# A change to a kernel

A Trainium2 kernel in raw Bass. Each change is traced through the code before it is run; then its result is given, and at the end why.

## The inputs

From the reference program:

~~~python
kernel_name = 'mk_lm_tower_d2_tok_ids256_r4_230e69'
~~~

The reference program's inputs, by name, type and shape:

~~~text
x: int32 [2, 1024]
L0_tok_W: float32 [50257, 64]
L0_attn_Wq: float32 [64, 64]
L0_attn_Wkv: float32 [128, 64]
L0_attn_Wproj: float32 [64, 64]
L0_attn_bproj: float32 [64]
L0_ffn_ln1_w: float32 [64]
L0_ffn_ln2_w: float32 [64]
L0_ffn_wq: float32 [64, 64]
L0_ffn_wk: float32 [32, 64]
L0_ffn_wv: float32 [32, 64]
L0_ffn_wo: float32 [64, 64]
L0_ffn_router_w: float32 [8, 64]
L0_ffn_w1: float32 [8, 170, 64]
L0_ffn_w2: float32 [8, 64, 170]
L0_ffn_w3: float32 [8, 170, 64]
L1_attn_u_w: float32 [192, 64]
L1_attn_u_b: float32 [192]
L1_attn_v_w: float32 [192, 64]
L1_attn_v_b: float32 [192]
L1_attn_o_w: float32 [64, 192]
L1_attn_o_b: float32 [64]
L1_attn_t_w: float32 [64, 64]
L1_attn_t_b: float32 [64]
L1_attn_pos_w: float32 [8, 1]
L1_attn_pos_b: float32 [8]
L1_attn_rpe_lw: float32 [3, 8, 8]
L1_attn_rpe_lb: float32 [3, 8]
L1_attn_out_w: float32 [192, 8]
L1_attn_out_b: float32 [192]
L1_ffn_weight: float32 [64, 64]
L1_ffn_bias: float32 [64]
~~~

## The kernel

This version passes the check below. Parts that the changes do not touch are left out, as marked.

~~~python
from contextlib import ExitStack
import numpy as np
import concourse.bass as bass
from concourse import mybir
F32 = mybir.dt.float32
F32R = mybir.dt.float32r
BF16 = mybir.dt.bfloat16
I32 = mybir.dt.int32
ALU = mybir.AluOpType
ACT = mybir.ActivationFunctionType
AXX = mybir.AxisListType.X
P = 128
B, N, C = 2, 1024, 64
NT = N // P
# ... lines 15 to 21 left out
LAYERS = 3
# ... lines 23 to 142 left out
def spread(v, dim, n):
    v = v.unsqueeze(dim)
    shape = list(v.shape)
    shape[dim] = n
    return v.broadcast_to(shape)
def build(nc, idx, emb, pe, wpack, rpack, epack, ident, bfc, rope, tm, tu, tk, out):
    with ExitStack() as ctx:
# ... lines 150 to 162 left out
        h = sb("h", [P, NT, B, C])
        xc = sb("xc", [P, NT, B, C])
        sq = sb("sq", [P, NT, B, C])
        x1 = sb("x1", [P, NT, B, C])
        xT = sb("xT", [P, N])
        st = sb("st", [P, 12, NT * B])
# ... lines 169 to 211 left out
        zacc = (xc[:].rearrange("p j b c -> p (j b c)"), sq[:].rearrange("p j b c -> p (j b c)"))
# ... lines 213 to 233 left out
        pe_s, va1, kf1, qf1, qr, kr_, gt, rh, geo = plan(
            share, ([NT, C], F32), ([NT, 132], F32), ([NT, B, C], F32), ([N], F32), ([N], F32), ([N], F32),
# ... lines 236 to 246 left out
        dve_chain, act_chain, pool_chain = sem("dve_chain"), sem("act_chain"), sem("pool_chain")
        names = {}
        def S(name):
            if name not in names:
                names[name] = sem(name)
            return names[name]
# ... lines 253 to 256 left out
        def _(sp):
# ... lines 258 to 267 left out
            for b in range(B):
                sp.dma_start(kst[MROW:KROWS, b * NKV:b * NKV + NKV].rearrange("p g t -> p (g t)").rearrange("p (n t) -> p n t", t=P),
                             spread(bfc[0:65:32, at:at + P], 1, NKV * N // P)).then_inc(ld_ones, 16)
# ... lines 271 to 318 left out
            for a in range(2):
                sp.wait_ge(S("final%d" % a), 1)
                sp.dma_start(out[:, a * 512:(a + 1) * 512],
                             sq[:, 4 * a:4 * a + 4].rearrange("p j b c -> p (j b c)")).then_inc(S("stored"), 16)
            sp.wait_ge(S("stored"), 32)
        @block.gpsimd
        def _(pool):
            def step(ins):
                chain[0] += 1
                ins.then_inc(pool_chain, 1)
                pool.wait_ge(pool_chain, chain[0])
            chain = [0]
            pool.wait_ge(ld_idx, 16)
            for j in range(NT):
                for b in range(B):
                    n = j * B + b
                    nc.gpsimd.indirect_dma_start(
                        xc[:, j, b, :], None, emb,
# ... lines 337 to 343 left out
            nc.gpsimd.tensor_tensor(h[:].rearrange("p j b c -> p j (b c)"), h[:].rearrange("p j b c -> p j (b c)"),
                                    spread(W("bproj"), 1, NT), ALU.add).then_inc(S("constants"), 1)
# ... lines 346 to 351 left out
            def duplicate(n):
                pcs, (first, end, by), value = ((pieces_q0, Q_SLOTS[0], 1), (pieces_k, K_SLOTS[0], 2), (pieces_q1, Q_SLOTS[0], 5))[n]
                pool.wait_ge(S("rounded"), value)
                nc.gpsimd.tensor_copy(pcs[:, first + by:end:by], spread(pcs[:, first], 1, 2)).then_inc(S("copies"), 1)
# ... lines 356 to 359 left out
            pool.wait_ge(S("n2"), 3)
            nc.gpsimd.tensor_tensor(x1[:].rearrange("p j b c -> p (j b) c"), xc[:].rearrange("p j b c -> p (j b) c"),
                                    spread(st[:, 4], 2, C), ALU.mult).then_inc(S("copies"), 1)
            def late_constants():
# ... lines 364 to 368 left out
                left = xc[0:96].rearrange("p j b c -> p (j b c)")[:, 0:2 * D1].rearrange("p (x c) -> p x c", x=2)
# ... lines 370 to 412 left out
            def of_token(k, a):
                return spread(st[:, k, 8 * a:8 * a + 8], 2, NE)
# ... lines 415 to 443 left out
            PT(st[:, 3, 0:8], st[:, 2, 0:8], halves[:], ALU.pow).then_inc(S("roots"), 1)
            for t in range(4):
                b, hf = t % 2, 1 - t // 2
                for pr in range(NPAIR):
# ... lines 448 to 457 left out
                    if n == 2 * NPAIR + 2:
                        pool.wait_ge(S("mean_squares"), 6)
                        PT(st[:, 3, 8:16], st[:, 2, 8:16], halves[:], ALU.pow).then_inc(S("roots"), 1)
# ... lines 461 to 483 left out
            nc.gpsimd.tensor_tensor(st[:, 3, 0:8], st[:, 1, 0:8], halves[:], ALU.pow).then_inc(S("t3_root"), 1)
            rows = lambda t, a: t[:, 4 * a:4 * a + 4].rearrange("p j b c -> p j (b c)")
            def biased(a):
                nc.gpsimd.tensor_tensor(rows(x1, a), rows(h, a), spread(W("b4"), 1, 4), ALU.add).then_inc(S("h_biased"), 1)
# ... lines 488 to 491 left out
            nc.gpsimd.tensor_tensor(st[:, 3, 0:8], st[:, 2, 0:8], halves[:], ALU.pow).then_inc(S("h_std"), 1)
# ... lines 493 to 496 left out
            nc.gpsimd.tensor_tensor(rows(sq, 0), rows(xc, 0), rows(x1, 0), ALU.add).then_inc(S("final0"), 1)
        @block.tensor
        def _(pe):
# ... lines 500 to 519 left out
            for i in range(LAYERS + 1):
                pe.wait_ge(S("r_sq"), i + 1)
                mm(ps[:, 0, 0:2 * P], RP("ones"), rh[:, 1]).then_inc(S("r_ss"), 1)
                if i < LAYERS:
                    pe.wait_ge(S("r_act"), i + 1)
                    mm(ps[:, 1, 0:2 * P], RP("l%d" % i), rh[:, 3]).then_inc(S("r_lin"), 1)
            pe.wait_ge(S("r_act"), LAYERS + 1)
            nc.tensor.transpose(ps[:, 7, 0:P], rh[:, 3, 0:P], idt[:])
            nc.tensor.transpose(ps[:, 7, P:2 * P], rh[:, 3, P:2 * P], idt[:]).then_inc(S("r_T"), 1)
# ... lines 529 to 531 left out
            transposes(sq, 2, S("n1"), S("T1"))
# ... lines 533 to 559 left out
            transposes(sq, 4, S("attn1"), S("T1b"))
# ... lines 561 to 580 left out
            transposes(sq, 2, S("n2"), S("T2"))
# ... lines 582 to 620 left out
            def score_rows(m, n):
# ... lines 622 to 629 left out
                if part == 1:
                    o = ps[:, bank, 0:len(heads) * wd].rearrange("p (h t) -> p h t", t=wd)[:, :, wd - P:wd]
                    ins = mm(o, ident_b, spread(mask_ts, 1, len(heads)), start=False, stop=True)
# ... lines 633 to 681 left out
            def token_transposes(c):
# ... lines 683 to 685 left out
                for j in range(4):
                    ins = nc.tensor.transpose(ps[:, bank, j * P:(j + 1) * P], sq[:, 4 * c + j].rearrange("p b c -> p (b c)"), idt[:])
# ... lines 688 to 821 left out
            def third_transposes(a, bank):
                pe.wait_ge(S("n3"), 2 - a)
                for j in range(4):
                    ins = nc.tensor.transpose(ps[:, bank, j * P:(j + 1) * P], x1[:, 4 * a + j].rearrange("p b c -> p (b c)"), idt[:])
# ... lines 826 to 912 left out
                    for c in range(3):
                        ins = nc.tensor.transpose(ps[:, 4 + n % 2, c * P:(c + 1) * P],
                                                  y3[:, n % 2, c * P:(c + 1) * P], idt[:])
                    ins.then_inc(S("yTp"), 1)
            def output_projection(blk, k):
                n = 4 * blk + 2 * k
                pe.wait_ge(S("yT3"), n + 2)
                for c in range(3):
                    ins = mm(ps[:, O3_BANKS[blk][k], 2 * k * P:2 * k * P + 2 * P], W("o3", c * P, (c + 1) * P), yT3[:, n:n + 2, c, :],
                             start=(c == 0), stop=(c == 2))
                ins.then_inc(S("o3"), 1)
            def residual_projection(a):
                pe.wait_ge(S("d3"), 4 * (a + 1))
                for j in range(4):
                    ins = mm(ps[:, a, j * P:(j + 1) * P], tmp[:, (4 * a + j) * P:(4 * a + j + 1) * P], W("t3"))
                ins.then_inc(S("t3"), 1)
            def last_projection(a):
                pe.wait_ge(S("h_centred"), a + 1)
                for j in range(4):
                    ins = nc.tensor.transpose(ps[:, 2 + a, j * P:(j + 1) * P], xc[:, 4 * a + j].rearrange("p b c -> p (b c)"), idt[:])
                ins.then_inc(S("T4"), 1)
                pe.wait_ge(S("xT4"), a + 1)
                for j in range(4 * a, 4 * a + 4):
                    ins = mm(ps[:, 4 + a, (j % 4) * P:(j % 4 + 1) * P], xT[:, j * P:(j + 1) * P], W("w4"))
                ins.then_inc(S("o4"), 1)
            def inverse(unit, kt):
                blk, u = unit // NU, unit % NU
                if kt == 0:
                    if unit < 2:
                        pe.wait_ge(S("prd"), 2 * (10 + unit))
                    else:
                        pe.wait_ge(S("inv_read"), unit - 1)
                pe.wait_ge(S("spectra%d" % blk), kt + 1)
                for s in range(2):
                    ins = mm(ps[:, 2 * (unit % 2) + s, 0:384], tk_s[:, s, kt, u * P:(u + 1) * P],
                             osp[:, blk * NK + kt, s], start=(kt == 0), stop=(kt == NK - 1))
                if kt == NK - 1:
                    ins.then_inc(S("inv"), 1)
            for unit, kt in FIRST_INVERSES:
                inverse(unit, kt)
            for unit in (2, 3):
                for kt in range(NK):
                    inverse(unit, kt)
                    if (unit, kt) == (2, 0):
                        back_transposes(0)
                    if (unit, kt) == (2, 2):
                        back_transposes(1)
                    if (unit, kt) == (3, 0):
                        back_transposes(2)
                    if (unit, kt) == (3, 1):
                        residual_projection(0)
                if unit == 2:
                    pe.wait_ge(S("uv_silu"), 2 * NT)
                    output_projection(0, 0)
                    output_projection(0, 1)
            output_projection(1, 0)
            back_transposes(NB * NU - 1)
            output_projection(1, 1)
            residual_projection(1)
            last_projection(0)
            keep_warm(10, 7)
            last_projection(1)
        @block.scalar
        def _(act):
            chain = [0]
            def step(ins):
                chain[0] += 1
                ins.then_inc(act_chain, 1)
                act.wait_ge(act_chain, chain[0])
            def evac(bank, done_wait, value, out_sem, scale=None):
                act.wait_ge(done_wait, value)
                if scale is None:
                    nc.scalar.copy(xT[:, 0:512], ps[:, bank]).then_inc(out_sem, 1)
                else:
                    nc.scalar.activation(xT[:, 0:512], ps[:, bank], ACT.Copy, scale=scale).then_inc(out_sem, 1)
            def squares(i, src):
                for a in range(2):
                    act.wait_ge(S("centred"), 2 * (i - 1 - (i > 2)) + a + 1)
                    nc.scalar.activation(sq[:, 4 * a:4 * a + 4], src[:, 4 * a:4 * a + 4], ACT.Square).then_inc(S("squared"), 1)
            loads = [0]
# ... lines 993 to 998 stand in the diff
                lo, hi = SLICES[a]
                act.wait_ge(S("first_centred"), a + 1)
                nc.scalar.activation(sq[:, lo:hi], xc[:, lo:hi], ACT.Square).then_inc(S("first_squared"), 1)
            act.wait_ge(ld_rp, 16)
            nc.scalar.activation(rh[:, 0], RP("lag"), ACT.Identity, scale=RP("pw"), bias=RP("pb")).then_inc(S("r_h"), 1)
            for i in range(LAYERS + 1):
                act.wait_ge(S("r_ss"), i + 1)
                if i >= 1:
                    act.wait_ge(S("r_scale"), i)
                nc.scalar.activation(rh[:, 2], ps[:, 0, 0:2 * P], ACT.Sqrt, scale=1.0 / R).then_inc(S("r_rms"), 1)
            for a in range(len(SLICES)):
                first_squares(a)
            act.wait_ge(S("mean_squares"), NORMS["var1"])
            nc.scalar.activation(st[:, 3], st[:, 2], ACT.Sqrt).then_inc(S("roots"), 1)
            evac(2, S("T1"), 1, S("xT1_lo"))
            next_function(ACT.Exp)
            for a in range(2):
                act.wait_ge(S("kmin"), a + 1)
                nc.scalar.activation(kf1[:, 4 * a:4 * a + 4], kf1[:, 4 * a:4 * a + 4], ACT.Exp).then_inc(S("kexp"), 1)
            for a in range(2):
                act.wait_ge(S("kv1"), a + 3)
                nc.scalar.copy(va1[:, 4 * a:4 * a + 4, 0:P], ps[:, 2 + a].rearrange("p (j x) -> p j x", j=4)).then_inc(S("va1"), 1)
            for c in range(2):
                act.wait_ge(S("qmin"), c + 1)
                nc.scalar.activation(qf1[:, c * 512:(c + 1) * 512], tmp[:, c * 512:(c + 1) * 512], ACT.Exp).then_inc(S("qexp"), 1)
            next_function(ACT.Sqrt)
            evac(4, S("T1b"), 1, S("xT1b_lo"))
            def squares_of(i, a):
                act.wait_ge(S("centred"), 2 * (i - 1 - (i > 2)) + a + 1)
                nc.scalar.activation(sq[:, 4 * a:4 * a + 4], xc[:, 4 * a:4 * a + 4], ACT.Square).then_inc(S("squared"), 1)
            squares_of(1, 0)
            for s in range(2):
                act.wait_ge(S("gf"), s + 1)
                nc.scalar.copy(gt[:, s], ps[:, 4 + s]).then_inc(S("gt_done"), 1)
            nc.scalar.copy(gt2[:, 1:P], ps[:, 4, 1:P]).then_inc(S("gt_done"), 1)
            act.wait_ge(S("gf"), 3)
            nc.scalar.copy(gt2[:, 0:1], ps[:, 6, 0:1]).then_inc(S("gt_done"), 1)
            squares_of(1, 1)
            def af_copy(n, bank):
                act.wait_ge(S("afp"), n + 1)
                dst = afx[:, 1] if n == 2 * NK else af[:, n // 2, n % 2]
                nc.scalar.copy(dst.rearrange("p d c -> p (d c)").rearrange("p (x c) -> p x c", x=2),
                               ps[:, bank:bank + 2, 0:288]).then_inc(S("af_done"), 1)
# ... lines 1042 to 1052 stand in the diff
                act.wait_ge(S(("rotated", "rest")[part]), value)
                dst = pcs[:, first:end:by] if part else pcs[:, first]
                nc.scalar.copy(dst, spread(src, 1, 2) if part else src).then_inc(S("rounded"), 1)
            act.wait_ge(S("gf"), 3)
            piece(1, 1, pieces_q0, Q_SLOTS, 0, qr[:, 0:512])
            piece(2, 2, pieces_k, K_SLOTS, 0, kr)
            piece(3, 1, pieces_q0, Q_SLOTS, 1, tmp[:, 0:512])
            piece(4, 2, pieces_k, K_SLOTS, 1, krest)
            def late_copy(n):
                af_copy(n, (2, 4)[(n - EARLY_AF) % 2])
            late_copy(EARLY_AF)
            late_copy(EARLY_AF + 1)
            act.wait_ge(S("v2"), 1)
            act.wait_ge(S("constants"), CONSTANTS["va2_ones"])
            nc.scalar.copy(va2[:, :, :, :, 0:HD],
                           ps[:, 7].rearrange("p (j b k d) -> p j b k d", j=NT, b=B, k=NKV)).then_inc(S("va2"), 1)
            late_copy(EARLY_AF + 2)
            piece(5, 3, pieces_q1, Q_SLOTS, 0, qr[:, 512:N])
            late_copy(EARLY_AF + 3)
            piece(6, 3, pieces_q1, Q_SLOTS, 1, tmp[:, 512:N])
            next_function(ACT.Exp)
            for n in range(EARLY_AF + 2 + LATE_AF, 2 * NK + 1):
                late_copy(n)
            act.wait_ge(S("af_done"), 1)
            nc.scalar.copy(afx[:, 0], af[:, 0, 0]).then_inc(S("af_done"), 1)
            def y_copy(k):
                act.wait_ge(S("pv"), UNIT_END[k] // 2)
                if k >= 4:
                    b, c, _ = COL_UNITS[k - 4]
                    act.wait_ge(S("ring"), RING_ORDER.index(("y", b, c)) + 1)
                nc.scalar.copy(yT[:, k % 4], ps[:, 7]).then_inc(S("yT"), 1)
            act.wait_ge(S("ring_read"), RING_ORDER.index(("top", 0, 0)) + 1)
            act.dma_start(qst[MROW:KROWS, 0, 0:NH], mrow[0:12 * NH, 0]).then_inc(S("top_rows0"), 16)
            for n, (k, j) in enumerate(COL_STEPS):
                act.wait_ge(S("cols"), n + 1)
                for group in SLOT_STACKS.get(n, ()):
                    act.wait_ge(S("stacks%d" % group), STACKED[group])
                if n >= PT_SLOTS:
                    act.wait_ge(S("pv"), (n - PT_SLOTS) // 2 + 1)
                lo, bank = step_from(n), 2 + 2 * (n % 2)
                nc.scalar.activation(pt[:, n % PT_SLOTS, :, lo:512], ps[:, bank:bank + 2, lo:512], ACT.Exp,
                                     scale=HD ** -0.5).then_inc(S("exp_done"), 1)
                if n - 4 in UNIT_END[:-1]:
                    y_copy(UNIT_END.index(n - 4))
            y_copy(len(COL_UNITS) - 2)
            y_copy(len(COL_UNITS) - 1)
            next_function(ACT.Sqrt)
            def second_squares(a):
                act.wait_ge(S("ring_read"), RING_ORDER.index(("o", a, 0)) + 1)
                nc.scalar.activation(sq[:, 4 * a:4 * a + 4], x1[:, 4 * a:4 * a + 4], ACT.Square).then_inc(S("squared"), 1)
            def expert_rows(a, b, bank):
                act.wait_ge(S("Te"), 2 * (1 - a) + b + 1)
                nc.scalar.activation(xs[:, b, 512 * a:512 * a + 512], ps[:, bank], ACT.Copy, scale=W("ln2")).then_inc(S("xs_high"), 1)
            def chances(a):
                act.wait_ge(S("lmax"), 2 - a)
                at = slice(64 * a, 64 * a + 64)
                nc.scalar.activation(rw[:, 1, at], rw[:, 0, at], ACT.Exp).then_inc(S("lexp"), 1)
            def weight_rows(a):
                act.wait_ge(S("wT"), 2 - a)
                act.wait_ge(S("constants"), CONSTANTS["wst_zero"])
                nc.scalar.copy(wst[0:96, 512 * a:512 * a + 512], ps[0:96, 7]).then_inc(S("wst"), 1)
            second_squares(1)
            act.wait_ge(S("mean_squares"), 4)
            nc.scalar.activation(st[:, 3, 8:16], st[:, 2, 8:16], ACT.Sqrt).then_inc(S("roots"), 1)
            next_function(ACT.Exp)
            expert_rows(1, 0, 3)
            expert_rows(1, 1, 4)
            chances(1)
            next_function(ACT.Silu)
            def third_columns(a, bank, done):
                act.wait_ge(S("T3"), 2 - a)
                at = L * a
                nc.scalar.copy(xT[:, at:at + L // 2], ps[:, bank, 0:L // 2][:, ::-1]).then_inc(done, 1)
                nc.scalar.copy(xT[:, at + L // 2:at + L], ps[:, bank, L // 2:L]).then_inc(done, 1)
            def uv_silu(k):
                act.wait_ge(S("uv"), k + 1)
                kind, tile = UV[k]
                dst = vs[:, (tile + 4) % NT] if kind == "v" else us[:, tile]
                nc.scalar.activation(dst.rearrange("p (b c) -> p b c", b=B), ps[:, UV_BANKS[k]:UV_BANKS[k] + 2, 0:D1],
                                     ACT.Silu).then_inc(S("uv_silu"), 1)
            for n in range(ALL_PAIRS):
                for n3 in range(3):
# ... lines 1135 to 1149 left out
                    if (n, n3) == (10, 1):
                        act.wait_ge(S("centred"), 3)
                        nc.scalar.activation(sq[:, 4:8], xc[:, 4:8], ACT.Square).then_inc(S("squared"), 1)
# ... lines 1153 to 1166 left out
            next_function(ACT.Sqrt)
            act.wait_ge(S("centred"), 4)
            nc.scalar.activation(sq[:, 0:4], xc[:, 0:4], ACT.Square).then_inc(S("squared"), 1)
            act.wait_ge(S("mean_squares"), 7)
            nc.scalar.activation(st[:, 3, 0:8], st[:, 2, 0:8], ACT.Sqrt).then_inc(S("roots"), 1)
# ... lines 1172 to 1181 left out
            def branch_square(a):
                act.wait_ge(S("t3_sum"), a + 1)
                nc.scalar.activation(part(sq, a), part(xc, a), ACT.Square).then_inc(S("t3_squared"), 1)
            def branch_silu(a):
                act.wait_ge(S("t3_scaled"), a + 1)
                nc.scalar.activation(part(xc, a), part(xc, a), ACT.Silu).then_inc(S("t3_silu"), 1)
            def last_square(a):
                act.wait_ge(S("h_centred"), a + 1)
                nc.scalar.activation(part(sq, a), part(xc, a), ACT.Square).then_inc(S("h_squared"), 1)
# ... lines 1191 to 1205 left out
            next_function(ACT.Sqrt)
# ... lines 1207 to 1209 left out
            nc.scalar.activation(st[:, 3, 8:16], st[:, 1, 8:16], ACT.Sqrt).then_inc(S("t3_root"), 1)
            next_function(ACT.Silu)
            branch_silu(1)
            next_function(ACT.Sqrt)
# ... lines 1214 to 1217 left out
            nc.scalar.activation(st[:, 3, 8:16], st[:, 2, 8:16], ACT.Sqrt).then_inc(S("h_std"), 1)
        @block.vector
        def _(dve):
            V = nc.vector
            chain = [0]
            def step(ins):
                chain[0] += 1
                ins.then_inc(dve_chain, 1)
                dve.wait_ge(dve_chain, chain[0])
# ... lines 1227 to 1232 left out
            def per_token(v):
                return spread(v, 2, C)
# ... lines 1235 to 1238 left out
            def half3(t, a):
                return t[:, 4 * a:4 * a + 4].rearrange("p j b c -> p (j b) c")
# ... lines 1241 to 1244 left out
            def hst(k, a):
                return st[:, k, 8 * a:8 * a + 8]
            def square_sums(i, halves=(0, 1)):
                for n, a in enumerate(halves):
                    dve.wait_ge(S("squared"), 2 * (i - 1) + n + 1)
                    step(V.tensor_reduce(hst(1, a), half3(sq, a), AXX, ALU.add))
            def centre(i, var_sem, complete=None):
                for a in range(2):
                    if complete:
                        complete(a)
                    step(V.tensor_reduce(hst(0, a), half3(h, a), AXX, ALU.add))
                    V.scalar_tensor_tensor(out=half3(xc, a), in0=spread(hst(0, a), 2, C), scalar=-1.0 / C, in1=half3(h, a),
                                           op0=ALU.mult, op1=ALU.add).then_inc(S("centred"), 1)
                square_sums(i)
                V.tensor_scalar(st[:, 2], st[:, 1], 1.0 / C, 1e-5, ALU.mult, ALU.add).then_inc(var_sem, 1)
            def scale_rows(dst, src, k, done):
                for a in range(2):
                    V.tensor_tensor(half3(dst, a), half3(src, a), spread(hst(k, a), 2, C), ALU.mult).then_inc(done, 1)
# ... lines 1263 to 1278 left out
            def rpe_layer(i):
# ... lines 1280 to 1282 left out
                if i < LAYERS:
# ... lines 1284 to 1291 left out
                if i < LAYERS:
                    dve.wait_ge(S("r_lin"), i + 1)
                    step(V.scalar_tensor_tensor(out=rh[:, 0], in0=scale_r, scalar=RP("b%d" % i), in1=ps[:, 1, 0:2 * P],
                                                op0=ALU.mult, op1=ALU.add))
                else:
                    step(V.reciprocal(scale_r, scale_r))
                    V.scalar_tensor_tensor(out=rh[:, 3], in0=rh[:, 0], scalar=0.0, in1=scale_r, op0=ALU.max,
                                           op1=ALU.mult).then_inc(S("r_act"), 1)
            def embed(a):
# ... lines 1301 to 1303 left out
                total = st[:, 0, B * lo:B * hi]
                step(V.tensor_tensor(h[:, lo:hi], xc[:, lo:hi], spread(pe_s[:, lo:hi], 2, B), ALU.add))
                step(V.tensor_reduce(total, rows(h), AXX, ALU.add))
                V.scalar_tensor_tensor(out=rows(xc), in0=spread(total, 2, C), scalar=-1.0 / C, in1=rows(h),
                                       op0=ALU.mult, op1=ALU.add).then_inc(S("first_centred"), 1)
            def first_sums(a):
                lo, hi = SLICES[a]
                dve.wait_ge(S("first_squared"), a + 1)
                step(V.tensor_reduce(st[:, 1, B * lo:B * hi], sq[:, lo:hi].rearrange("p j b c -> p (j b) c"), AXX, ALU.add))
            for i in range(LAYERS + 1):
                rpe_layer(i)
            dve.wait_ge(ld_pe, 16)
            embed(0)
            embed(1)
            first_sums(0)
            embed(2)
            first_sums(1)
            first_sums(2)
            V.tensor_scalar(st[:, 2], st[:, 1], 1.0 / C, 1e-5, ALU.mult, ALU.add).then_inc(S("mean_squares"), 1)
            dve.wait_ge(S("roots"), NORMS["std1"])
            step(V.reciprocal(st[:, 4], st[:, 3]))
            scale_rows(sq, xc, 4, S("n1"))
            evac(3, S("T1"), 2, S("xT1_hi"))
            dve.wait_ge(S("r_T"), 1)
            step(V.tensor_copy(rh[:, 1], ps[:, 7, 0:2 * P]))
            others = rh[:, 1, 64:NW * 64].rearrange("p (d x) -> p d x", d=NW - 1)
            step(V.tensor_tensor(others, others, spread(rh[:, 1, 0:64], 1, NW - 1), ALU.subtract))
            dve.wait_ge(S("geo_constants"), 2)
            for d in range(NW):
                plus, minus = (rh[:, 1, (2 * d + sd) * 32:(2 * d + sd + 1) * 32].rearrange("p (q r) -> p q r", r=R)
                               for sd in range(2))
                V.tensor_tensor(geo[:, 0, :, d * GR:d * GR + R], plus, minus, ALU.add).then_inc(S("geo_done"), 1)
                V.tensor_tensor(geo[:, 1, :, d * GR:d * GR + R], plus, minus, ALU.subtract).then_inc(S("geo_done"), 1)
            dve.wait_ge(S("xT1_lo"), 1)
            dve.wait_ge(S("xT1_hi"), 1)
            k2 = kf1.rearrange("p j b c -> p (j b c)")
            for a in range(2):
                g = slice(512 * a, 512 * a + 512)
                dve.wait_ge(S("kv1"), a + 1)
                V.tensor_scalar(k2[:, g], ps[:, a], 0.0, None, ALU.min).then_inc(S("kmin"), 1)
            for a in range(2):
                g = slice(512 * a, 512 * a + 512)
                dve.wait_ge(S("kexp"), a + 1)
                V.scalar_tensor_tensor(out=k2[:, g], in0=ps[:, a], scalar=0.0, in1=k2[:, g], op0=ALU.max,
                                       op1=ALU.add).then_inc(S("kf1"), 1)
            for c in range(2):
                dve.wait_ge(S("q1"), c + 1)
                V.tensor_scalar(tmp[:, c * 512:(c + 1) * 512], ps[:, 4 + c], 0.0, None, ALU.min).then_inc(S("qmin"), 1)
            def query_features(c):
                dve.wait_ge(S("qexp"), c + 1)
                q = qf1[:, c * 512:(c + 1) * 512]
                V.scalar_tensor_tensor(out=q, in0=ps[:, 4 + c], scalar=0.0, in1=q, op0=ALU.max, op1=ALU.add).then_inc(S("qf1"), 1)
            query_features(0)
            query_features(1)
            dve.wait_ge(S("ctx1"), 1)
            dve.wait_ge(ld_w, 16)
            V.tensor_tensor(cbd[:, 0:P], ps[:, 6, 0:P], W("mask_c"), ALU.mult).then_inc(S("cbd"), 1)
            V.tensor_scalar(cbd[:, P:144], W("mask_k"), ps[:, 6, P:P + 1], None, ALU.mult).then_inc(S("cbd"), 1)
            dve.wait_ge(S("constants"), CONSTANTS["h_biased"])
            nd = ps[:, 0:4].rearrange("p a (g x) -> p (a g) x", g=2)
            den = rw[:, 0].rearrange("p (j g) -> p j g", g=16)
            for a in range(2):
                js = slice(4 * a, 4 * a + 4)
                dve.wait_ge(S("nd1"), a + 1)
                step(V.tensor_scalar(den[:, js], nd[:, js, P:144], 1e-6, None, ALU.max))
                step(V.reciprocal(den[:, js], den[:, js]))
                V.tensor_tensor(sq[:, js].rearrange("p j b (g d) -> p j (b g) d", d=8),
                                nd[:, js, 0:P].rearrange("p j (g d) -> p j g d", d=8),
                                spread(den[:, js], 3, 8), ALU.mult).then_inc(S("attn1"), 1)
            evac(5, S("T1b"), 2, S("xT1b_hi"))
            complete = add_bank(h, 0, S("o1"))
            for a in range(2):
                complete(a)
                step(V.tensor_reduce(hst(0, a), half3(h, a), AXX, ALU.add))
                V.scalar_tensor_tensor(out=half3(xc, a), in0=spread(hst(0, a), 2, C), scalar=-1.0 / C, in1=half3(h, a),
                                       op0=ALU.mult, op1=ALU.add).then_inc(S("centred"), 1)
            for a in range(2):
                dve.wait_ge(S("squared"), a + 1)
                step(V.tensor_reduce(hst(1, a), half3(sq, a), AXX, ALU.add))
                V.tensor_scalar(hst(2, a), hst(1, a), 1.0 / C, 1e-5, ALU.mult, ALU.add)
# ... lines 1384 to 1391 stand in the diff
                dve.wait_ge(S("af_done"), 2 * NK + 2)
                at = slice(part * E_PART, min(NSPLIT, (part + 1) * E_PART))
                V.tensor_copy(e_hi[:, at], e_raw[:, at]).then_inc(S("e_high"), 1)
                dve.wait_ge(S("e_high"), part + 1)
                V.tensor_tensor(e_lo[:, at], e_raw[:, at], e_hi[:, at].bitcast(F32), ALU.subtract).then_inc(S("e_low"), 1)
            evac(3, S("T2"), 2, S("xT2_hi"), scale=W("ln1"))
            dve.wait_ge(ld_rope, 48)
            def turn(n, banks, dst, rest, tables):
                dve.wait_ge(S("qk2"), 2 * n + 1)
                V.tensor_tensor(dst, ps[:, banks], tables[0], ALU.mult).then_inc(S("rope_read"), 1)
                dve.wait_ge(S("qk2"), 2 * n + 2)
                V.tensor_tensor(rest, ps[:, banks + 1], tables[1], ALU.mult).then_inc(S("rope_read"), 1)
                dve.wait_ge(S("rope_read"), 2 * n + 2)
                V.tensor_tensor(dst, dst, rest, ALU.add).then_inc(S("rotated"), 1)
            def rest_of(value, x, pcs, slots, rest):
                dve.wait_ge(S("rounded"), value)
                V.tensor_tensor(rest, x, pcs[:, slots[0][0]], ALU.subtract).then_inc(S("rest"), 1)
            def last_piece(value, pcs, slots, rest, done):
                dve.wait_ge(S("rounded"), value)
                V.tensor_tensor(pcs[:, slots[2][0]], rest, pcs[:, slots[1][0]], ALU.subtract).then_inc(done, 1)
            turn(0, 4, qr[:, 0:512], tmp[:, 0:512], [rope_s[:, x, 0:512] for x in range(2)])
            turn(1, 6, kr, krest, [rope_k[:, x] for x in range(2)])
            rest_of(1, qr[:, 0:512], pieces_q0, Q_SLOTS, tmp[:, 0:512])
            rest_of(2, kr, pieces_k, K_SLOTS, krest)
            last_piece(3, pieces_q0, Q_SLOTS, tmp[:, 0:512], S("q_pieces"))
            last_piece(4, pieces_k, K_SLOTS, krest, S("k_pieces"))
            turn(2, 0, qr[:, 512:N], tmp[:, 512:N], [rope_s[:, x, 512:N] for x in range(2)])
            rest_of(5, qr[:, 512:N], pieces_q1, Q_SLOTS, tmp[:, 512:N])
            def top_view(m, part):
                return rw[:, m, 16 * part:16 * part + 16].rearrange("p (h i) -> p h i", i=4)
            def reduce_rows(n, m, item):
                i, heads, _, wd, part = ROW_ITEMS[m][item]
                at = heads[0] - TOP_UNITS[m][2][0]
                src = ps[:, BANK_OF[n], 0:len(heads) * wd].rearrange("p (h t) -> p h t", t=wd)
                V.tensor_reduce(top_view(m, part)[:, at:at + len(heads), i], src, AXX, ALU.max, negate=True).then_inc(S("ring_read"), 1)
            def divide(n, b, c):
                y = ps[:, BANK_OF[n]].rearrange("p (j h d) -> p j h d", j=4, h=NH)
                at = 16 * (2 * b + c)
                dn = rw[:, 6, at:at + 16].rearrange("p (j h) -> p j h", h=NH)
                step(V.tensor_copy(dn, y[:, :, :, HD]))
                step(V.reciprocal(dn, dn))
                V.tensor_tensor(sq[:, 4 * c:4 * c + 4, b, :].rearrange("p j (h d) -> p j h d", d=HD), y[:, :, :, 0:HD],
                                spread(dn, 3, HD), ALU.mult).then_inc(S("ring_read"), 1)
            def ring_item(n):
                kind, x, y = RING_ORDER[n]
                bank = BANK_OF[n]
                if n == 2:
                    last_piece(6, pieces_q1, Q_SLOTS, tmp[:, 512:N], S("q_pieces"))
                dve.wait_ge(S("ring"), n + 1)
                if kind == "rows":
                    reduce_rows(n, x, y)
                    if y == len(ROW_ITEMS[x]) - 1 and TOP_UNITS[x][1] == 1:
                        cols = 4 * len(TOP_UNITS[x][2])
                        dve.wait_ge(S("ring_read"), n + 1)
                        V.tensor_tensor(rw[:, x, 16:16 + cols], rw[:, x, 0:cols], rw[:, x, 16:16 + cols],
                                        ALU.min).then_inc(S("top_all"), 1)
                elif kind == "top":
                    rows = 12 * len(TOP_UNITS[x][2])
                    if x >= 2:
                        dve.wait_ge(S("top_rows%d" % (x % 2)), 16 * (x // 2))
                    V.tensor_copy(mrow[0:rows, x % 2], ps[0:rows, bank, 0:P]).then_inc(S("ring_read"), 1)
                elif kind == "y":
                    divide(n, x, y)
                elif kind == "yT":
                    V.tensor_copy(xT[:, x * 512:(x + 1) * 512], ps[:, bank]).then_inc(S("ring_read"), 1)
                else:
                    V.tensor_tensor(half2(x1, x), half2(x1, x), ps[:, bank], ALU.add).then_inc(S("ring_read"), 1)
            def second_sums(a):
                dve.wait_ge(S("squared"), 4 - a)
                step(V.tensor_reduce(hst(1, a), half3(sq, a), AXX, ALU.add))
                V.tensor_scalar(hst(2, a), hst(1, a), 1.0 / C, 1e-6, ALU.mult, ALU.add).then_inc(S("mean_squares"), 1)
            def second_scale(a, b):
                if b == 0:
                    dve.wait_ge(S("roots"), 5 - a)
                    step(V.reciprocal(hst(4, a), hst(3, a)))
                r = hst(4, a).rearrange("p (j b) -> p j b", b=B)[:, :, b]
                V.tensor_tensor(twice_x[:, 4 * a:4 * a + 4, b], spread(x1[:, 4 * a:4 * a + 4, b], 2, 2), spread(spread(r, 2, 2), 3, C),
                                ALU.mult).then_inc(S("fhl"), 1)
            def low_rows(a, b, bank):
                dve.wait_ge(S("xs_high"), 2 * (1 - a) + b + 1)
# ... lines 1472 to 1476 left out
            def largest(a):
# ... lines 1478 to 1480 left out
                V.tensor_tensor(table(0, a), lg, spread(hst(5, a), 2, NE), ALU.subtract).then_inc(S("lmax"), 1)
            def total(a):
                dve.wait_ge(S("lexp"), 2 - a)
                step(V.tensor_reduce(hst(6, a), table(1, a), AXX, ALU.add))
                V.reciprocal(hst(6, a), hst(6, a)).then_inc(S("pick"), 1)
            def best(a, k):
                dve.wait_ge(S("route"), 4 * (1 - a) + 1 + 2 * k)
                step(V.tensor_reduce(hst(7 + k, a), table(2 + k, a), AXX, ALU.max))
                V.tensor_tensor(table(4, a), table(2 + k, a), spread(hst(7 + k, a), 2, NE), ALU.is_equal).then_inc(S("pick"), 1)
            def lowest(a, k):
                dve.wait_ge(S("route"), 4 * (1 - a) + 2 + 2 * k)
                if k == 1:
                    step(V.tensor_tensor(hst(7, a), hst(7, a), hst(8, a), ALU.add))
                    step(V.tensor_scalar(hst(7, a), hst(7, a), 1e-9, None, ALU.add))
                    step(V.reciprocal(hst(7, a), hst(7, a)))
                step(V.tensor_reduce(hst(9, a), table(4, a), AXX, ALU.min))
                V.tensor_tensor(table(5 + k, a), W("enum", 0, 64).rearrange("p (g e) -> p g e", e=NE), spread(hst(9, a), 2, NE),
                                ALU.is_equal).then_inc(S("pick"), 1)
            def add_attention(a):
                step(V.tensor_tensor(half2(h, a), half2(h, a), half2(x1, a), ALU.add))
# ... lines 1501 to 1532 left out
            def third_centre(a):
                step(V.tensor_reduce(hst(0, a), half3(h, a), AXX, ALU.add))
                V.scalar_tensor_tensor(out=half3(xc, a), in0=spread(hst(0, a), 2, C), scalar=-1.0 / C, in1=half3(h, a),
                                       op0=ALU.mult, op1=ALU.add).then_inc(S("centred"), 1)
            def third_variance(a):
                dve.wait_ge(S("squared"), 6 - a)
                step(V.tensor_reduce(hst(1, a), half3(sq, a), AXX, ALU.add))
                V.tensor_scalar(hst(2, a), hst(1, a), 1.0 / C, 1e-5, ALU.mult, ALU.add).then_inc(S("mean_squares"), 1)
            def third_scale(a):
                dve.wait_ge(S("roots"), 7 - a)
                step(V.reciprocal(hst(4, a), hst(3, a)))
                V.tensor_tensor(half3(x1, a), half3(xc, a), spread(hst(4, a), 2, C), ALU.mult).then_inc(S("n3"), 1)
# ... lines 1545 to 1604 left out
            def products(n):
# ... lines 1606 to 1614 left out
                V.tensor_tensor(own, pcs, spread(af[:, kt, ::-1, d], 2, B), ALU.mult).then_inc(S("prd"), 1)
                V.tensor_tensor(cross, pcs, spread(sc, 2, B), ALU.mult).then_inc(S("prd"), 1)
# ... lines 1617 to 1636 left out
            step(V.tensor_tensor(flat2(h), flat2(h), flat2(x1), ALU.add))
# ... lines 1638 to 1658 left out
            def branch_sum(a):
                dve.wait_ge(S("t3"), a + 1)
                V.tensor_tensor(halfj(xc, a), ps[:, a].rearrange("p (j x) -> p j x", j=4), spread(W("tb"), 1, 4),
                                ALU.add).then_inc(S("t3_sum"), 1)
            def branch_squares(a):
                dve.wait_ge(S("t3_squared"), a + 1)
                V.tensor_reduce(hst(1, a), half3(sq, a), AXX, ALU.add).then_inc(S("t3_mean"), 1)
            def branch_scale(a):
                dve.wait_ge(S("t3_root"), a + 1)
                step(V.tensor_scalar(hst(3, a), hst(3, a), float(D1) ** -0.5, 1e-8, ALU.mult, ALU.add))
                step(V.reciprocal(hst(4, a), hst(3, a)))
                V.tensor_tensor(half3(xc, a), half3(xc, a), spread(hst(4, a), 2, C), ALU.mult).then_inc(S("t3_scaled"), 1)
            def add_branch(a):
                dve.wait_ge(S("t3_silu"), a + 1)
                V.tensor_tensor(half2(h, a), half2(h, a), half2(xc, a), ALU.add).then_inc(S("h_new"), 1)
            def last_variance(a):
                dve.wait_ge(S("h_squared"), a + 1)
                step(V.tensor_reduce(hst(1, a), half3(sq, a), AXX, ALU.add))
                V.tensor_scalar(hst(2, a), hst(1, a), 1.0 / C, 1e-5, ALU.mult, ALU.add).then_inc(S("h_var"), 1)
            def last_scale(a):
                dve.wait_ge(S("h_std"), a + 1)
                step(V.reciprocal(hst(4, a), hst(3, a)))
                dve.wait_ge(S("o4"), a + 1)
                V.tensor_tensor(half3(xc, a), ps[:, 4 + a].rearrange("p (g c) -> p g c", c=C), spread(hst(4, a), 2, C),
                                ALU.mult).then_inc(S("w4_scaled"), 1)
            def centre_sum(a):
                dve.wait_ge(S("h_new"), a + 1)
                step(V.tensor_reduce(hst(0, a), half3(h, a), AXX, ALU.add))
            def centre_last(a):
                V.scalar_tensor_tensor(out=half3(xc, a), in0=spread(hst(0, a), 2, C), scalar=-1.0 / C, in1=half3(h, a),
# ... lines 1689 to 1716 left out
            V.tensor_tensor(half2(sq, 1), half2(xc, 1), half2(x1, 1), ALU.add).then_inc(S("final1"), 1)
def positions():
    pos = np.arange(N, dtype=np.float32)[:, None]
    d = np.arange(C)
    inv = np.power(np.float32(10000.0), -((d - d % 2).astype(np.float32) / np.float32(C))).astype(np.float32)
    ang = (pos * inv).astype(np.float32).astype(np.float64)
    pe = np.where(d % 2 == 0, np.sin(ang), np.cos(ang)).astype(np.float32)
    return np.ascontiguousarray(pe.reshape(NT, P, C).transpose(1, 0, 2))
# ... lines 1725 to 1747 left out
def kernel(**inputs):
# ... lines 1749 to 1760 left out
    turned = lambda m: m.reshape(-1, HD, C)[:, rot].reshape(-1, C)
# ... lines 1762 to 1806 left out
    for i in range(LAYERS):
# ... lines 1808 to 1821 left out
    for name, key in (("w1", "L0_ffn_w1"), ("w3", "L0_ffn_w3")):
        src = a[key]
        t = np.zeros((12, P, C), f32)
# ... lines 1825 to 1828 left out
        t = t.transpose(2, 0, 1).reshape(C, -1)
# ... lines 1830 to 1834 left out
    t = np.zeros((P, NPAIR, 2, C), f32)
# ... lines 1836 to 1839 left out
    ep[:, ECOLS["ii"][0]:ECOLS["ii"][1]] = np.concatenate([np.eye(C, dtype=f32)] * 2)
# ... lines 1841 to 1858 left out
    args["out"] = nc.dram_tensor("out", (P, NT * B * C), F32, kind="ExternalOutput").ap()
# ... lines 1860 to 1862 left out
    return np.ascontiguousarray(np.asarray(o).reshape(P, NT, B, C).transpose(2, 1, 0, 3).reshape(B, N, C))
~~~

## The check

Each version is built for the chip and then run in the instruction-level simulator with its race detector on. The run must end, and the outputs must be finite and agree with the reference within bounds. A version can fail by a data race, a semaphore race, a deadlock, NaN or inf, wrong values, a read of memory that it has not written, or a refusal by the build. The simulator fills memory that was never written with NaN and refuses most reads of bytes that still belong to an earlier tile.

## Change 1, to the kernel above

~~~diff
--- before.py
+++ after.py
@@ -993,6 +993,8 @@
             def next_function(func):
                 nc.scalar.activation(unused[:, loads[0]:loads[0] + 1], idt[0:1, 0:1], func)
                 loads[0] += 1
+            def hst(k, a):
+                return st[:, k, 8 * a:8 * a + 8]
             act.wait_ge(ld_id, 16)
             next_function(ACT.Sqrt)
             def first_squares(a):
@@ -1042,11 +1044,14 @@
             def second_roots(a):
                 act.wait_ge(S("mean_squares"), NORMS["var2"] + a)
                 nc.scalar.activation(st[:, 3:7:3, 8 * a:8 * a + 8], st[:, 2:6:3, 8 * a:8 * a + 8], ACT.Sqrt).then_inc(S("roots"), 1)
-            second_roots(0)
+            second_roots(0); second_roots(1)
+            for a in range(2):
+                act.wait_ge(S("final1"), a+1)
+                nc.scalar.activation(hst(6, a), hst(5, a), ACT.Sqrt).then_inc(S("final0"), 1)
             for n in range(EARLY_AF):
                 af_copy(n, (2, 6, 4)[n])
                 if n == 0:
-                    second_roots(1)
+                    pass
             evac(2, S("T2"), 1, S("xT2_lo"), scale=W("ln1"))
             def piece(n, value, pcs, slots, part, src):
                 first, end, by = slots[part]
@@ -1384,8 +1389,13 @@
                 V.tensor_scalar(hst(5, a), hst(1, a), (1.0 + 1e-6) / C, 1e-11, ALU.mult, ALU.add).then_inc(S("mean_squares"), 1)
             for a in range(2):
                 dve.wait_ge(S("roots"), NORMS["std2"] + a)
-                step(V.reciprocal(hst(7, a), hst(6, a)))
-                V.tensor_tensor(half3(sq, a), half3(xc, a), spread(hst(7, a), 2, C), ALU.mult).then_inc(S("n2"), 1)
+                step(V.reciprocal(hst(4, a), hst(3, a)))
+                step(V.tensor_tensor(hst(5, a), hst(4, a), hst(4, a), ALU.mult))
+                step(V.tensor_tensor(hst(5, a), hst(5, a), hst(1, a), ALU.mult))
+                step(V.tensor_scalar(hst(5, a), hst(5, a), 1.0/C, 1e-6, ALU.mult, ALU.add))
+                V.tensor_copy(hst(5, a), hst(5, a)).then_inc(S("final1"), 1)
+                step(V.tensor_tensor(half3(x1, a), half3(xc, a), spread(hst(4, a), 2, C), ALU.mult))
+                dve.wait_ge(S("final0"),a+1);step(V.reciprocal(hst(7,a),hst(6,a)));V.tensor_tensor(half3(sq, a), half3(x1, a), spread(hst(7, a), 2, C), ALU.mult).then_inc(S("n2"), 1)
             V.reciprocal(st[:, 4], st[:, 3]).then_inc(S("n2"), 1)
             def split_experts(part):
                 dve.wait_ge(ld_e, 32)
~~~

### Trace

1. The hunks, in order.
   - Hunk 1 (scalar block): adds a helper `hst(k, a)`, giving `st[:, k, 8a:8a+8]`.
   - Hunk 2 (scalar block): `second_roots(1)` moves from after the first `af_copy` to directly after `second_roots(0)`. A new loop for a = 0, 1 waits on `S("final1")` >= a+1, writes `hst(6, a)` as the Sqrt of `hst(5, a)`, and increments `S("final0")`. The old call site becomes `pass`.
   - Hunk 3 (vector block): the one-step scale is replaced. Row 4 = 1/row 3, row 5 is rebuilt in three stepped ops and a copy that increments `S("final1")`, and `x1` = `xc` times row 4. Then come a wait on `S("final0")` >= a+1, row 7 = 1/row 6, and `sq` = `x1` times row 7 with `n2` incremented.

2. Do the new names resolve in the scalar block? `hst` is defined before its use there, and `st` is the shared [P, 12, 16] SBUF tensor. Rows 5 and 6 lie inside the 12 rows. Both operands are fp32 SBUF [128, 8] slices, legal for an activation. Nothing in the build objects.

3. Can the new handshake deadlock?
   - ACT has already issued `squares_of(1, 0)` and `squares_of(1, 1)`. DVE's variance loop therefore gets `squared` 1 and 2 and raises `mean_squares` twice, so both `second_roots` calls run and raise `roots` by two.
   - DVE, a=0: the `roots` wait passes, row 5 is made, and `final1` becomes 1. ACT leaves its wait, writes row 6 and raises `final0` to 1. DVE then passes `dve.wait_ge(S("final0"),a+1)` with value 1.
   - a=1: `final1` becomes 2 and `final0` becomes 2. The DVE wait for 2 passes.
   - Neither engine needs an `af_copy` in between. The first `af_copy` is only delayed, and the printed DVE lines in this stretch wait only on `roots` and `final0`. No cycle appears.

4. Is the `st` traffic ordered?
   - `second_roots(a)` reads rows 2 and 5 and writes rows 3 and 6 in columns 8a to 8a+7. DVE overwrites `hst(5, a)` only after `dve.wait_ge(S("roots"), NORMS["std2"] + a)`, so ACT's read is complete.
   - For a=0 the possibly running `second_roots(1)` touches columns 8:16 and DVE touches 0:8, which are disjoint.
   - ACT's second write of `hst(6, a)` follows its first through `roots`, then DVE, then `final1`.
   - Each DVE read-after-write has a `step` wait. The plain `tensor_copy` into `hst(5, a)` follows a stepped op, and its only new reader, ACT, waits on `final1`.
   - The tail `V.reciprocal(st[:, 4], st[:, 3])` rewrites row 4 after the stepped `x1` products that read it. The unstepped `sq` product reads row 7 only.

5. `x1` is now written by DVE and later by Pool. Pool waits `pool.wait_ge(S("n2"), 3)`, and `n2` has exactly three increments here: two from the `sq` products that read `x1`, and one from the last reciprocal. All must finish for the count to be 3. The DVE writes and reads are therefore ordered before Pool rewrites `x1` with the same product. Whether an omitted line uses `x1` a little earlier is not visible.

6. Do the values still agree? With v = row 1 / C, row 4 is 1/sqrt(v+1e-5), and new row 5 is v/(v+1e-5) + 1e-6. The product of both scales is 1/sqrt(v + 1e-6(v+1e-5)), that is 1/sqrt(v(1+1e-6)+1e-11), which is exactly the old row 5 formula. The arithmetic of this stretch survives, up to rounding.

7. Are `final0` and `final1` free names? `S(name)` returns the one semaphore stored in `names`, so the names are shared by all blocks.
   - Before: `final0` had one printed increment, Pool's last `rows(sq, 0)` add. `final1` had one, DVE's last `half2(sq, 1)` add.
   - SP consumes them: `sp.wait_ge(S("final%d" % a), 1)`, then `sp.dma_start(out[:, a * 512:(a + 1) * 512], sq[:, 4 * a:4 * a + 4]...)`. The threshold stays at 1 in both trips.

8. Counts after the change: `final0` reaches 1 at ACT's a=0 Sqrt, 2 at a=1, and 3 at Pool's final add. `final1` reaches 1 and 2 at DVE's two copies, and 3 at DVE's final add. SP's a=0 wait is thus met in the second normalisation, layers before `sq` holds a result. Its a=1 wait is met there as well.

9. Could something else hold SP back? The omitted SP lines 271 to 318 may contain waits that delay it, and these cannot be read. The final Pool add signals only `final0`, and the final DVE add only `final1`; the printed store has no other wait. An earlier SP wait cannot order the store after those adds unless it waits on those very increments or on a signal that follows them. A threshold of 1 no longer implies either one.

10. Consequence: the store reads `sq[:, 0:4]` while Pool's `rows(sq, 0)` write, ACT's `last_square` writes and DVE's `divide` writes can still be ahead. The same holds for `sq[:, 4:8]`. The Trainium skill's DMA page places any semaphore wait on the issuing sequencer before dispatch, so nothing holds the transfer after that. The read and the writes of the same SBUF bytes are unordered. On most schedules `out` would also receive stale values.

11. Is it rather a semaphore race? ACT's two increments and Pool's last one on `final0` come in a fixed order, through `n2` and everything after it. SP's >= 1 is always first met by the same ACT increment. The count is deterministic but means the wrong thing, so the fault appears on the data.

12. Weighing: the handshake itself is sound in progress, order and value. The reuse of `final0` and `final1` releases both output stores early on every schedule. The race detector would be expected to flag the `sq` read against a later `sq` write before the outputs are compared; wrong values come second. The forecast is a data race on `sq`.

Verdict before the run: it fails with a data race (chance of passing: 3 in 100).

### Result

The version failed with a data race.

~~~text
RaceCondition: Single-core race (core 0)
WRITE(sq) without proper synchronization with prior op READ(sq) that updates stored to 32, but this WRITE only waited on stored >= 0. The prior op is SDMA packets on HWDGE queue of SP (qSPDynamicHW) engines 0,1,2,3,4,5,6,7,8,9,10,11,12,13,14,15 (#49 on engine 0).
Prior Instruction I-118 :  SP DMACopy wait:S[final1]>=1 out=[dt.float32@out_set+512:[[1024, 128], [1, 512]]] in=[dt.float32@sq_set+512:[[1024, 128], [1, 512]]] queue=qSPDynamicHW mode=Copy oob_is_err=True cce_op=AluOpType.bypass single_packet=False ant_dge_precooked=True  update:S[stored]+=16
Current Instruction I-3195 : DVE TensorTensor wait:S[dve_chain]>=42 out=[dt.float32@sq_set+512:[[1024, 128], [128, 4], [1, 64]]] in=[dt.float32@ps_set:[[4096, 128], [32, 16], [1, 16]], dt.float32@rw_set+784:[[1024, 128], [1, 16], [0, 16]]] op=AluOpType.mult  update:S[ring_read]++1
~~~

## Trying a fix

Steps 7 to 10 found it. I-118 is the SP store of `sq` from offset 512, released by `S[final1]>=1`, which the added `tensor_copy` satisfies; I-3195 is the `divide` write. `final0` has the same slip. The repair must move both directions to semaphores that release no store.

~~~diff
--- before.py
+++ after.py
@@ -1047,6 +1047,6 @@
             second_roots(0); second_roots(1)
             for a in range(2):
-                act.wait_ge(S("final1"), a+1)
-                nc.scalar.activation(hst(6, a), hst(5, a), ACT.Sqrt).then_inc(S("final0"), 1)
+                act.wait_ge(S("first_centred"), len(SLICES) + a + 1)
+                nc.scalar.activation(hst(6, a), hst(5, a), ACT.Sqrt).then_inc(S("first_squared"), 1)
             for n in range(EARLY_AF):
                 af_copy(n, (2, 6, 4)[n])
@@ -1394,7 +1394,9 @@
                 step(V.tensor_tensor(hst(5, a), hst(5, a), hst(1, a), ALU.mult))
                 step(V.tensor_scalar(hst(5, a), hst(5, a), 1.0/C, 1e-6, ALU.mult, ALU.add))
-                V.tensor_copy(hst(5, a), hst(5, a)).then_inc(S("final1"), 1)
+                V.tensor_copy(hst(5, a), hst(5, a)).then_inc(S("first_centred"), 1)
                 step(V.tensor_tensor(half3(x1, a), half3(xc, a), spread(hst(4, a), 2, C), ALU.mult))
-                dve.wait_ge(S("final0"),a+1);step(V.reciprocal(hst(7,a),hst(6,a)));V.tensor_tensor(half3(sq, a), half3(x1, a), spread(hst(7, a), 2, C), ALU.mult).then_inc(S("n2"), 1)
+                dve.wait_ge(S("first_squared"), len(SLICES) + a + 1)
+                step(V.reciprocal(hst(7, a), hst(6, a)))
+                V.tensor_tensor(half3(sq, a), half3(x1, a), spread(hst(7, a), 2, C), ALU.mult).then_inc(S("n2"), 1)
             V.reciprocal(st[:, 4], st[:, 3]).then_inc(S("n2"), 1)
             def split_experts(part):
~~~

`first_centred` and `first_squared` already run from DVE to ACT and back, once per slice, and their printed waits end at `len(SLICES)`. The handshake takes the next two counts of each, ordered after the earlier ones, and no semaphore is added. The stores again wait for the closing adds. A left-out increment of either name would break the counts, and a left-out use of `x1` could clash; both are unlikely. A pass is expected. Chance of passing: 88 in 100.

The patched version passed the check.

The run confirms that the patched version passes and that the detector accepts both stores; it was not run on a chip. The patch cures the fault: `final0` and `final1` are again raised, in the printed lines, by the closing adds alone. It keeps the whole change and adds no order beyond the handshake that the change asked for. New names were not the only repair that the rule allows, although the text before the run says that both directions must move: by the printed counts, each store could instead wait for 3, which only its closing add supplies. That form was not run. No run tested one direction alone, so the `final0` half is not proven to have raced by itself. That left-out lines do not increment the two borrowed names was an assumption.

## Why change 1 failed

The deciding rule comes from the code and the message: `S(name)` returns one semaphore per name, and a wait for 1 does not show that the closing add has run once an earlier increment can supply the 1. Before the change each name had one printed increment, the final add into its half of `sq`, and that protected the stores. A chip could be harmed too: by the code, the released store can copy intermediate `sq` data to `out`, and nothing printed repeats the store.

The trace in hindsight. The forecast was right. Steps 7 to 10 decided it, and step 10 named DVE's `divide` among the later writers, which is the reported pair's writer. Step 8's counts recompute: each semaphore reaches 3 with the final add. Step 9 rested partly on left-out SP lines; the message settles that doubt for the `final1` store, since the detector finds it unordered with the `divide` write. The `final0` store has the same flaw, but no message names it. The patched version keeps the handshake's shape and the new `x1` traffic, so the check found no fault in what steps 3 to 6 cleared.

To carry over. When an added handshake reuses a named semaphore, list every existing wait on that name and check whether the new increments meet its threshold before the original producer has run. Where the new increments are ordered after the old ones, offset the new thresholds by the old count. A wait meant for an increment that comes after the new ones can be repaired by raising its threshold to match, or by giving the handshake another name.
